# A change to a kernel

A Trainium2 kernel in Tile for eight cores. Each change is traced through the code before it is run; then its result is given, and at the end why.

## The reference

~~~python
import numpy as np
import jax
import jax.numpy as jnp
def _softmax(x, axis=-1):
    return jax.nn.softmax(x, axis=axis)
def _gelu(x):
    return jax.nn.gelu(x, approximate=True)
def _silu(x):
    return jax.nn.silu(x)
def _sigmoid(x):
    return jax.nn.sigmoid(x)
def _layernorm(x, axis=-1, eps=1e-05):
    m = jnp.mean(x, axis=axis, keepdims=True)
    v = jnp.var(x, axis=axis, keepdims=True)
    return (x - m) / jnp.sqrt(v + eps)
def _scatter_add(tgt, idx, src, axis=0):
    return tgt.at[idx].add(src)
def _segment_sum(src, seg, n):
    return jax.ops.segment_sum(src, seg, n)
kernel_name = 'mk_adj_resnorm_d1_adj_r2_84101d'
def setup_float32(seed: int=0):
    np.random.seed(seed)
    _w = jnp.asarray
    def _rec_inputs():
        import jax
        import jax.numpy as jnp
        _gk = jax.random.key(0)
        x = -0.0005207 + 1.001 * jax.random.normal(jax.random.fold_in(_gk, 1), (4096, 128), jnp.float32)
        _a = jax.random.bernoulli(jax.random.fold_in(_gk, 2), 0.00195312, (4096, 4096))
        _a = jnp.logical_or(_a, jnp.swapaxes(_a, -1, -2))
        _a = jnp.logical_or(_a, jnp.eye(4096, dtype=bool))
        _af = _a.astype(jnp.float32)
        _af = _af * jax.random.uniform(jax.random.fold_in(_gk, 3), (4096, 4096), jnp.float32, 0.05, 5.41998)
        adj = _af
        return (x, adj)
    x, adj = _rec_inputs()
    def _L0_gnn_setup():
        import jax, jax.numpy as jnp
        import numpy as np
        N = 4096
        C = 128
        key = jax.random.key(0)
        k1, k2, k3 = jax.random.split(key, 3)
        x = jax.random.normal(k1, (N, C), dtype=jnp.float32)
        evals = jax.random.uniform(k2, (N,), dtype=jnp.float32)
        evecs = jax.random.normal(k3, (N, N), dtype=jnp.float32)
        t = jnp.ones((1,), dtype=jnp.float32)
        return {'x': x, 'evals': evals, 'evecs': evecs, 't': t}
    _L0_gnn_all = _L0_gnn_setup()
    _L0_gnn_in = {k: v for k, v in _L0_gnn_all.items() if k in ('evals', 't')}
    del _L0_gnn_all
    return {'x': x, 'adj': adj, 'L0_gnn_evals': _L0_gnn_in['evals'], 'L0_gnn_t': _L0_gnn_in['t']}
def reference_float32(x, adj, L0_gnn_evals, L0_gnn_t):
    import jax
    import jax.numpy as jnp
    def _L0_gnn_ref(x, evals, evecs, t):
        import jax, jax.numpy as jnp
        import numpy as np
        N = 4096
        C = 128
        t_eff = jnp.clip(t[0], 1e-08, None)
        x_spec = jnp.einsum('nk,nc->kc', evecs, x)
        coefs = jnp.exp(-evals * t_eff)[:, None]
        out = jnp.einsum('nk,kc->nc', evecs, coefs * x_spec)
        return out
    x = _layernorm(x + _L0_gnn_ref(x, L0_gnn_evals, adj, L0_gnn_t), axis=-1)
    return x
_drawn_inputs = setup_float32
def setup_float32(seed=0):
    import zlib
    import numpy as np
    out = dict(_drawn_inputs(seed))
    spreads = {}
    factors = {}
    for name, (base, spread) in spreads.items():
        noise = np.random.default_rng([zlib.crc32(name.encode()), seed]).standard_normal(out[name].shape)
        drawn = base * np.exp(spread * noise) if base else spread * noise
        out[name] = jnp.asarray(drawn.astype(out[name].dtype))
    for name, factor in factors.items():
        out[name] = (out[name] * factor).astype(out[name].dtype)
    return out
def setup_inputs():
    return {k: jnp.asarray(v).astype(jnp.bfloat16) for k, v in setup_float32(0).items()}
def reference(**inputs):
    out = reference_float32(**{k: v.astype(jnp.float32) for k, v in inputs.items()})
    return jax.tree.map(lambda v: v.astype(jnp.bfloat16), out)
~~~

## The kernel

This version passes the check below.

~~~python
from concourse import mybir, bass
from concourse import masks
from concourse.libnrt import PhysicalAddress, get_dma_mask_from_physical, logical_to_physical_core_id
FP32 = mybir.dt.float32
BF16 = mybir.dt.bfloat16
ACT = mybir.ActivationFunctionType
ALU = mybir.AluOpType
ET = mybir.EngineType
def input_shard_spec():
    return {
        "x": ("core_a", None),
        "adj": ("core_a", ("core_b", "hbm")),
        "L0_gnn_evals": (("core_b", "hbm"),),
    }
def peer(arm, rank):
    lg = arm.logical - arm.logical % 8 + rank
    phys = logical_to_physical_core_id(lg, arm.node_id_4, trn_type="TRN2")
    return PhysicalAddress.from_phys(phys), get_dma_mask_from_physical(arm.pa.phys, phys)
def engines_of(mask, lo, n):
    found = [e for e in range(16) if mask >> e & 1][lo:lo + n]
    assert len(found) == n
    return sum(1 << e for e in found)
def kernel(tc, ins, outs):
    nc = tc.nc
    x, adj, ev, t = ins["x"], ins["adj"], ins["L0_gnn_evals"], ins["L0_gnn_t"]
    out = outs[0]
    PSUM = bass.MemoryType.PSUM
    with (
        tc.tile_pool(name="big", bufs=1) as big,
        tc.tile_pool(name="ps_x", bufs=2, space=PSUM) as ps_x,
        tc.tile_pool(name="ps_y", bufs=1, space=PSUM) as ps_y,
        tc.tile_pool(name="ps_o", bufs=1, space=PSUM) as ps_o,
    ):
        xv = x.rearrange("(p j) c -> p j c", p=128)
        av = adj.rearrange("(p j) k -> p j k", p=128)
        pid = nc.sync.partition_id()
        tb = big.tile([4, 1], BF16, name="tb")
        evs = big.tile([4, 256], BF16, name="evs")
        x_sb, a_sb = [], [[None] * 4 for _ in range(4)]
        for g in range(4):
            for jx in range(4):
                at = big.tile([128, 4, 256], BF16, name=f"a{g}_{jx}")
                nc.sync.dma_start(out=at[:], in_=av[:, jx * 4:(jx + 1) * 4, g * 256:(g + 1) * 256])
                a_sb[g][jx] = at
                if g == 0:
                    xt = big.tile([128, 4, 128], BF16, name=f"x{jx}")
                    nc.sync.dma_start(out=xt[:], in_=xv[:, jx * 4:(jx + 1) * 4, :])
                    x_sb.append(xt)
                if g == 0 and jx == 1:
                    nc.scalar.dma_start(out=evs[:], in_=ev.rearrange("(g k) -> g k", g=4))
                    nc.scalar.dma_start(out=tb[:], in_=t[:].unsqueeze(0).broadcast_to([4, 1]))
        xr = big.tile([128, 512], BF16, name="xr")
        xrv = x.rearrange("(a m j) c -> m a (j c)", a=4, m=128)
        nc.sync.dma_start(out=xr[:], in_=xrv[:, bass.ds(pid % 4, 1), :].squeeze(1))
        ident = big.tile([128, 128], BF16, name="ident")
        masks.make_identity(nc, ident[:])
        sel = big.tile([128, 4, 4, 32], BF16, name="sel")
        nc.gpsimd.memset(sel[:], 0.0)
        nc.gpsimd.affine_select(out=sel[:], in_=sel[:], compare_op=ALU.not_equal, fill=1.0,
                                base=0, pattern=[[-32, 4], [0, 4], [-1, 32]], channel_multiplier=1)
        selv = sel[:].rearrange("p q a b -> p q (a b)")
        identf = big.tile([4, 4], FP32, name="identf")
        nc.gpsimd.tensor_copy(identf[:], ident[0:4, 0:4])
        mine = [big.tile([128, 2, 128], BF16, name=f"mine{g}") for g in range(4)]
        theirs = [big.tile([128, 2, 128], BF16, name=f"theirs{g}") for g in range(4)]
        both = [big.tile([128, 2, 128], BF16, name=f"both{g}") for g in range(4)]
        yrep = [[big.tile([128, 2, 2, 128], BF16, name=f"yrep{g}_{b}") for b in range(2)] for g in range(4)]
        T = [big.tile([128, 4, 4, 32, 4], FP32, name=f"T{g}") for g in range(4)]
        part = [big.tile([128, 4, 256], BF16, name=f"part{w}") for w in range(2)]
        recv = [big.tile([128, 4, 256], BF16, name=f"recv{w}") for w in range(2)]
        every = [big.tile([128, 8, 256], BF16, name=f"every{w}") for w in range(2)]
        res = [big.tile([128, 256], BF16, name=f"res{w}") for w in range(2)]
        coef = big.tile([128, 2, 4], FP32, name="coef")
        o_ps = [ps_o.tile([128, 4, 128], FP32, name=f"o{a}") for a in range(4)]
        xs_ps = [None] * 4
        with (
            tc.manual_schedule(engines={ET.PE, ET.DVE, ET.Activation}),
            tc.collective(replica_groups=[list(range(8))], shared_outs=[*(th[:] for th in theirs), *(r[:] for r in recv), *(e[:] for e in every)], sems=8) as cc,
        ):
            zero = big.tile([128, 512], BF16, name="zero")
            nc.vector.memset(zero[:], 0.0)
            eps = big.tile([128, 1], FP32, name="eps")
            nc.vector.memset(eps[:], 1e-5)
            def warm(n):
                wp = ps_y.tile([128, 512], FP32, name="yA")
                for _ in range(n):
                    nc.tensor.matmul(wp[:], lhsT=zero[:, 0:128], rhs=zero[:], start=True, stop=True)
            def s1(g, jx):
                if jx == 0:
                    xs_ps[g] = ps_x.tile([128, 2, 128], FP32, name="xs")
                for J in range(4):
                    for e in range(2):
                        nc.tensor.matmul(xs_ps[g][:, e, :], lhsT=a_sb[g][jx][:, J, e::2], rhs=x_sb[jx][:, J, :],
                                         start=(jx == 0 and J == 0 and e == 0), stop=(jx == 3 and J == 3), skip_group_check=True)
                src = a_sb[g][jx][:].rearrange("p j k -> p (j k)").bitcast(FP32).rearrange("p (j q i) -> p j q i", j=4, q=4)
                nc.vector.transpose(T[g][:, :, :, :, jx], src)
            def exchange(g):
                nc.scalar.activation(out=mine[g][:, 0, :], in_=xs_ps[g][:, 0, :], func=ACT.Copy, scale=coef[:, 0, g:g + 1])
                nc.scalar.activation(out=mine[g][:, 1, :], in_=xs_ps[g][:, 1, :], func=ACT.Copy, scale=coef[:, 1, g:g + 1])
                for arm in tc.SwitchCoreId([ET.Pool], n=256):
                    pa, mask = peer(arm, arm.logical % 8 ^ 4)
                    cc.remote_dma(theirs[g][:], mine[g][:], remote_sem=cc.sems[g], pid=pa.pnc, routing_id=pa.rid,
                                  dma_engine_mask=engines_of(mask, 0, 8))
                cc.wait_inc(cc.sems[g], 8, acquire=[theirs[g][:]])
            def replicate(g):
                y = [ps_y.tile([128, 2, 2, 128], FP32, name=n) for n in ("yA", "yB")]
                nc.vector.tensor_add(both[g][:], mine[g][:], theirs[g][:])
                for qq in range(4):
                    nc.tensor.matmul(y[qq // 2][:, qq % 2, :, :].rearrange("p e c -> p (e c)"), lhsT=selv[:, qq, :],
                                     rhs=both[g][:].rearrange("p e c -> p (e c)"), start=True, stop=True)
                nc.vector.tensor_copy(yrep[g][0][:], y[0][:])
                nc.scalar.copy(yrep[g][1][:], y[1][:])
            def s2(g, J):
                for qq in range(4):
                    for e in range(2):
                        for a in range(4):
                            rows = slice(32 * a, 32 * a + 32)
                            w = T[g][rows, J, qq, :, :].rearrange("p m n -> p (m n)").bitcast(BF16)
                            nc.tensor.matmul(o_ps[a][:, J, :], lhsT=w[:, e::2], rhs=yrep[g][qq // 2][rows, qq % 2, e, :],
                                             start=(g == 0 and J == 0 and qq == 0 and e == 0), stop=(g == 3 and qq == 3 and e == 1),
                                             tile_position=(32 * a, 0), skip_group_check=True)
            warm(8)
            s1(0, 0)
            s1(0, 1)
            tf = big.tile([4, 1], FP32, name="tf")
            nc.vector.tensor_scalar(out=tf[:], in0=tb[:], scalar1=1e-8, scalar2=None, op0=ALU.max)
            et = big.tile([4, 256], FP32, name="et")
            nc.vector.tensor_scalar(out=et[:], in0=evs[:], scalar1=tf[:], scalar2=None, op0=ALU.mult)
            ex = big.tile([4, 256], FP32, name="ex")
            nc.scalar.activation(out=ex[:], in_=et[:], func=ACT.Exp, scale=-1.0)
            cps = ps_y.tile([128, 2, 4], FP32, name="yB")
            for e in range(2):
                nc.tensor.matmul(cps[:, e, :], lhsT=ex[:, e::2], rhs=identf[:], start=True, stop=True)
            nc.vector.tensor_copy(coef[:], cps[:])
            dummy = big.tile([4, 256], FP32, name="dummy")
            nc.scalar.activation(out=dummy[:], in_=ex[:], func=ACT.Sqrt)
            s1(0, 2)
            s1(0, 3)
            exchange(0)
            for jx in range(4):
                s1(1, jx)
            exchange(1)
            for jx in range(3):
                s1(2, jx)
            replicate(0)
            s1(2, 3)
            exchange(2)
            s2(0, 0)
            s1(3, 0)
            s2(0, 1)
            s1(3, 1)
            s2(0, 2)
            s1(3, 2)
            replicate(1)
            s2(0, 3)
            s1(3, 3)
            exchange(3)
            s2(1, 0)
            s2(1, 1)
            replicate(2)
            s2(1, 2)
            s2(1, 3)
            s2(2, 0)
            s2(2, 1)
            replicate(3)
            s2(2, 2)
            s2(2, 3)
            def evac(w):
                for a in range(4):
                    src, dst = o_ps[a][:, 2 * w:2 * w + 2, :].rearrange("p j c -> p (j c)"), part[w][:, a, :]
                    if a % 2 == 0:
                        nc.vector.tensor_copy(dst, src)
                    else:
                        nc.scalar.copy(dst, src)
                for arm in tc.SwitchCoreId([ET.Pool], n=256):
                    me = arm.logical % 8
                    sends = []
                    for a in range(4):
                        pa, mask = peer(arm, me - me % 4 + a)
                        sends.append(bass.RemoteDMATransfer(
                            dma_engine_mask=engines_of(mask, 4 * a, 4), srcs=[part[w][:, a, :]],
                            dsts=[bass.Dst(recv[w][:, me % 4, :], rid=pa.rid, pnc=pa.pnc, write_sem=cc.sems[4 + w].sem)]))
                    cc.remote_dma_fused(sends)
            ov = out.rearrange("(r m j) c -> m r (j c)", r=8, m=128)
            def finish(w, n):
                acc = ps_x.tile([128, 2, 128], FP32, name="xs")
                af = acc[:].rearrange("p j c -> p (j c)")
                nc.tensor.matmul(af, lhsT=ident[:], rhs=xr[:, 256 * w:256 * w + 256], start=True, stop=False)
                warm(n)
                cc.wait_inc(cc.sems[4 + w], 16, acquire=[recv[w][:]])
                for s in range(4):
                    nc.tensor.matmul(af, lhsT=ident[:], rhs=recv[w][:, s, :], start=False, stop=(s == 3))
                st = big.tile([128, 2, 6], FP32, name=f"st{w}")
                mv = big.tile([128, 2, 2], FP32, name=f"mv{w}")
                rs = big.tile([128, 2], FP32, name=f"rs{w}")
                nb = big.tile([128, 1], FP32, name=f"nb{w}")
                for J in range(2):
                    nc.vector.bn_stats(st[:, J, :], acc[:, J, :])
                for J in range(2):
                    nc.vector.bn_aggr(mv[:, J, :], st[:, J, :])
                nc.scalar.activation(out=rs[:], in_=mv[:, :, 1], func=ACT.Sqrt, bias=eps[:])
                nc.vector.reciprocal(rs[:], rs[:])
                nc.vector.scalar_tensor_tensor(out=nb[:], in0=mv[:, 1, 0:1], scalar=-1.0, in1=rs[:, 1:2], op0=ALU.mult, op1=ALU.mult)
                nc.scalar.activation(out=res[w][:, 128:256], in_=acc[:, 1, :], func=ACT.Identity, scale=rs[:, 1:2], bias=nb[:])
                nc.vector.tensor_scalar(out=res[w][:, 0:128], in0=acc[:, 0, :], scalar1=mv[:, 0, 0:1],
                                        scalar2=rs[:, 0:1], op0=ALU.subtract, op1=ALU.mult)
                for arm in tc.SwitchCoreId([ET.Pool, ET.SP], n=256):
                    me = arm.logical % 8
                    if me == 0:
                        nc.sync.dma_start(out=ov[:, 0, 256 * w:256 * w + 256], in_=res[w][:])
                        cc.wait_inc(cc.sems[6 + w], 3 * 16 + 4 * 8, acquire=[every[w][:]])
                        nc.sync.dma_start(out=ov[:, 1:8, 256 * w:256 * w + 256], in_=every[w][:, 1:8, :])
                    else:
                        pa, mask = peer(arm, 0)
                        n = 16 if me < 4 else 8
                        cc.remote_dma(every[w][:, me, :], res[w][:], remote_sem=cc.sems[6 + w], pid=pa.pnc, routing_id=pa.rid,
                                      dma_engine_mask=engines_of(mask, 0, n))
            s2(3, 0)
            s2(3, 1)
            evac(0)
            s2(3, 2)
            s2(3, 3)
            evac(1)
            finish(0, 3)
            finish(1, 0)
~~~

## The check

Each version is built for the chip and then run in the instruction-level simulator with its race detector on. The run must end, and the outputs must be finite and agree with the reference within bounds. A version can fail by a data race, a semaphore race, a deadlock, NaN or inf, wrong values, a read of memory that it has not written, or a refusal by the build. The simulator fills memory that was never written with NaN and refuses most reads of bytes that still belong to an earlier tile. Tile gives a tile its slot at its first write; tiles of one tag take their slots in the order in which the code first writes them, while other ready work may be reordered; a deadlock over slots is found when the kernel is built.

## Change 1, to the kernel above

~~~diff
--- before.py
+++ after.py
@@ -27,6 +27,7 @@
     PSUM = bass.MemoryType.PSUM
     with (
         tc.tile_pool(name="big", bufs=1) as big,
+        tc.tile_pool(name="stream", bufs=6) as stream,
         tc.tile_pool(name="ps_x", bufs=2, space=PSUM) as ps_x,
         tc.tile_pool(name="ps_y", bufs=1, space=PSUM) as ps_y,
         tc.tile_pool(name="ps_o", bufs=1, space=PSUM) as ps_o,
@@ -36,29 +37,26 @@
         pid = nc.sync.partition_id()
         tb = big.tile([4, 1], BF16, name="tb")
         evs = big.tile([4, 256], BF16, name="evs")
-        x_sb, a_sb = [], [[None] * 4 for _ in range(4)]
-        for g in range(4):
-            for jx in range(4):
-                at = big.tile([128, 4, 256], BF16, name=f"a{g}_{jx}")
-                nc.sync.dma_start(out=at[:], in_=av[:, jx * 4:(jx + 1) * 4, g * 256:(g + 1) * 256])
-                a_sb[g][jx] = at
-                if g == 0:
-                    xt = big.tile([128, 4, 128], BF16, name=f"x{jx}")
-                    nc.sync.dma_start(out=xt[:], in_=xv[:, jx * 4:(jx + 1) * 4, :])
-                    x_sb.append(xt)
-                if g == 0 and jx == 1:
-                    nc.scalar.dma_start(out=evs[:], in_=ev.rearrange("(g k) -> g k", g=4))
-                    nc.scalar.dma_start(out=tb[:], in_=t[:].unsqueeze(0).broadcast_to([4, 1]))
+        nc.scalar.dma_start(out=evs[:], in_=ev.rearrange("(g k) -> g k", g=4))
+        nc.scalar.dma_start(out=tb[:], in_=t[:].unsqueeze(0).broadcast_to([4, 1]))
+        x_sb, a_sb = [None] * 4, {}
+        def load(g, jx):
+            at = stream.tile([128, 4, 256], BF16, name="a")
+            nc.sync.dma_start(out=at[:], in_=av[:, jx * 4:(jx + 1) * 4, g * 256:(g + 1) * 256])
+            a_sb[g, jx] = at
+            if g == 0:
+                x_sb[jx] = big.tile([128, 4, 128], BF16, name=f"x{jx}")
+                nc.sync.dma_start(out=x_sb[jx][:], in_=xv[:, jx * 4:(jx + 1) * 4, :])
         xr = big.tile([128, 512], BF16, name="xr")
         xrv = x.rearrange("(a m j) c -> m a (j c)", a=4, m=128)
-        nc.sync.dma_start(out=xr[:], in_=xrv[:, bass.ds(pid % 4, 1), :].squeeze(1))
         ident = big.tile([128, 128], BF16, name="ident")
         masks.make_identity(nc, ident[:])
-        sel = big.tile([128, 4, 4, 32], BF16, name="sel")
+        sel = big.tile([128, 4, 32], BF16, name="sel")
         nc.gpsimd.memset(sel[:], 0.0)
-        nc.gpsimd.affine_select(out=sel[:], in_=sel[:], compare_op=ALU.not_equal, fill=1.0,
-                                base=0, pattern=[[-32, 4], [0, 4], [-1, 32]], channel_multiplier=1)
-        selv = sel[:].rearrange("p q a b -> p q (a b)")
+        for q in range(4):
+            nc.gpsimd.affine_select(out=sel[:], in_=sel[:], compare_op=ALU.not_equal, fill=1.0,
+                                    base=-32 * q, pattern=[[0, 4], [-1, 32]], channel_multiplier=1)
+        selv = sel[:].rearrange("p a b -> p (a b)")
         identf = big.tile([4, 4], FP32, name="identf")
         nc.gpsimd.tensor_copy(identf[:], ident[0:4, 0:4])
         mine = [big.tile([128, 2, 128], BF16, name=f"mine{g}") for g in range(4)]
@@ -66,16 +64,20 @@
         both = [big.tile([128, 2, 128], BF16, name=f"both{g}") for g in range(4)]
         yrep = [[big.tile([128, 2, 2, 128], BF16, name=f"yrep{g}_{b}") for b in range(2)] for g in range(4)]
         T = [big.tile([128, 4, 4, 32, 4], FP32, name=f"T{g}") for g in range(4)]
-        part = [big.tile([128, 4, 256], BF16, name=f"part{w}") for w in range(2)]
-        recv = [big.tile([128, 4, 256], BF16, name=f"recv{w}") for w in range(2)]
-        every = [big.tile([128, 8, 256], BF16, name=f"every{w}") for w in range(2)]
-        res = [big.tile([128, 256], BF16, name=f"res{w}") for w in range(2)]
+        wave = [(0, 384), (256, 128), (384, 128)]
+        part = [big.tile([128, 4, n], BF16, name=f"part{w}") for w, (_, n) in enumerate(wave)]
+        recv = [big.tile([128, 4, n], BF16, name=f"recv{w}") for w, (_, n) in enumerate(wave)]
+        every = [big.tile([128, 8, 256], BF16, name=f"every{h}") for h in range(2)]
+        res = [big.tile([128, 256], BF16, name=f"res{h}") for h in range(2)]
         coef = big.tile([128, 2, 4], FP32, name="coef")
-        o_ps = [ps_o.tile([128, 4, 128], FP32, name=f"o{a}") for a in range(4)]
         xs_ps = [None] * 4
+        y_ps = [None] * 4
+        def bank_a():
+            return [ps_o.tile([128, 4, 128], FP32, name=f"o{a}") for a in range(4)]
         with (
-            tc.manual_schedule(engines={ET.PE, ET.DVE, ET.Activation}),
-            tc.collective(replica_groups=[list(range(8))], shared_outs=[*(th[:] for th in theirs), *(r[:] for r in recv), *(e[:] for e in every)], sems=8) as cc,
+            tc.manual_schedule(engines={ET.PE, ET.DVE, ET.Activation, ET.Pool}),
+            tc.collective(replica_groups=[list(range(8))], sems=10,
+                          shared_outs=[*(th[:] for th in theirs), *(r[:] for r in recv), *(e[:] for e in every)]) as cc,
         ):
             zero = big.tile([128, 512], BF16, name="zero")
             nc.vector.memset(zero[:], 0.0)
@@ -86,39 +88,117 @@
                 for _ in range(n):
                     nc.tensor.matmul(wp[:], lhsT=zero[:, 0:128], rhs=zero[:], start=True, stop=True)
             def s1(g, jx):
+                load(g, jx)
+                if (g, jx) == (3, 3):
+                    nc.sync.dma_start(out=xr[:], in_=xrv[:, bass.ds(pid % 4, 1), :].squeeze(1))
+                a = a_sb[g, jx]
                 if jx == 0:
                     xs_ps[g] = ps_x.tile([128, 2, 128], FP32, name="xs")
                 for J in range(4):
                     for e in range(2):
-                        nc.tensor.matmul(xs_ps[g][:, e, :], lhsT=a_sb[g][jx][:, J, e::2], rhs=x_sb[jx][:, J, :],
+                        nc.tensor.matmul(xs_ps[g][:, e, :], lhsT=a[:, J, e::2], rhs=x_sb[jx][:, J, :],
                                          start=(jx == 0 and J == 0 and e == 0), stop=(jx == 3 and J == 3), skip_group_check=True)
-                src = a_sb[g][jx][:].rearrange("p j k -> p (j k)").bitcast(FP32).rearrange("p (j q i) -> p j q i", j=4, q=4)
+                src = a[:].rearrange("p j k -> p (j k)").bitcast(FP32).rearrange("p (j q i) -> p j q i", j=4, q=4)
                 nc.vector.transpose(T[g][:, :, :, :, jx], src)
             def exchange(g):
                 nc.scalar.activation(out=mine[g][:, 0, :], in_=xs_ps[g][:, 0, :], func=ACT.Copy, scale=coef[:, 0, g:g + 1])
-                nc.scalar.activation(out=mine[g][:, 1, :], in_=xs_ps[g][:, 1, :], func=ACT.Copy, scale=coef[:, 1, g:g + 1])
+                if g < 3:
+                    nc.scalar.activation(out=mine[g][:, 1, :], in_=xs_ps[g][:, 1, :], func=ACT.Copy, scale=coef[:, 1, g:g + 1])
+                else:
+                    nc.vector.tensor_scalar(out=mine[g][:, 1, :], in0=xs_ps[g][:, 1, :], scalar1=coef[:, 1, g:g + 1], scalar2=None, op0=ALU.mult)
                 for arm in tc.SwitchCoreId([ET.Pool], n=256):
                     pa, mask = peer(arm, arm.logical % 8 ^ 4)
                     cc.remote_dma(theirs[g][:], mine[g][:], remote_sem=cc.sems[g], pid=pa.pnc, routing_id=pa.rid,
                                   dma_engine_mask=engines_of(mask, 0, 8))
                 cc.wait_inc(cc.sems[g], 8, acquire=[theirs[g][:]])
-            def replicate(g):
-                y = [ps_y.tile([128, 2, 2, 128], FP32, name=n) for n in ("yA", "yB")]
-                nc.vector.tensor_add(both[g][:], mine[g][:], theirs[g][:])
-                for qq in range(4):
-                    nc.tensor.matmul(y[qq // 2][:, qq % 2, :, :].rearrange("p e c -> p (e c)"), lhsT=selv[:, qq, :],
-                                     rhs=both[g][:].rearrange("p e c -> p (e c)"), start=True, stop=True)
-                nc.vector.tensor_copy(yrep[g][0][:], y[0][:])
-                nc.scalar.copy(yrep[g][1][:], y[1][:])
-            def s2(g, J):
+                if g < 3:
+                    nc.gpsimd.tensor_add(both[g][:], mine[g][:], theirs[g][:])
+            def spread(g, src, first, last):
+                if first:
+                    y_ps[g] = [ps_y.tile([128, 2, 256], FP32, name=n) for n in ("yA", "yB")]
+                for h in range(2):
+                    for b in range(2):
+                        rows = slice(64 * h + 32 * b, 64 * h + 32 * b + 32)
+                        nc.tensor.matmul(y_ps[g][b][:, h, :], lhsT=selv[rows, :], rhs=src[rows, :, :].rearrange("p e c -> p (e c)"),
+                                         start=(first and h == 0), stop=last, tile_position=(64 * h + 32 * b, 0), skip_group_check=True)
+                if last:
+                    for b in range(2):
+                        dst = yrep[g][b][:].rearrange("p h e c -> p h (e c)")
+                        if g == 3 and b == 0:
+                            nc.vector.tensor_copy(dst, y_ps[g][b][:])
+                        else:
+                            nc.scalar.copy(dst, y_ps[g][b][:])
+            def s2(g, J, dst, start, stop):
                 for qq in range(4):
                     for e in range(2):
                         for a in range(4):
                             rows = slice(32 * a, 32 * a + 32)
                             w = T[g][rows, J, qq, :, :].rearrange("p m n -> p (m n)").bitcast(BF16)
-                            nc.tensor.matmul(o_ps[a][:, J, :], lhsT=w[:, e::2], rhs=yrep[g][qq // 2][rows, qq % 2, e, :],
-                                             start=(g == 0 and J == 0 and qq == 0 and e == 0), stop=(g == 3 and qq == 3 and e == 1),
+                            nc.tensor.matmul(dst[a], lhsT=w[:, e::2], rhs=yrep[g][qq % 2][rows, qq // 2, e, :],
+                                             start=(start and qq == 0 and e == 0), stop=(stop and qq == 3 and e == 1),
                                              tile_position=(32 * a, 0), skip_group_check=True)
+            def reduce(w, srcs):
+                for a in range(4):
+                    if a % 2 == 0:
+                        nc.vector.tensor_copy(part[w][:, a, :], srcs[a])
+                    else:
+                        nc.scalar.copy(part[w][:, a, :], srcs[a])
+                lo, n = wave[w]
+                for arm in tc.SwitchCoreId([ET.Pool], n=256):
+                    me = arm.logical % 8
+                    sends = []
+                    for d in range(1, 4):
+                        a = (me + d) % 4
+                        pa, mask = peer(arm, me - me % 4 + a)
+                        sends.append(bass.RemoteDMATransfer(
+                            dma_engine_mask=engines_of(mask, 5 * (d - 1), 5), srcs=[part[w][:, a, :]],
+                            dsts=[bass.Dst(recv[w][:, me % 4, :], rid=pa.rid, pnc=pa.pnc, write_sem=cc.sems[4 + w].sem)]))
+                    cc.remote_dma_fused(sends)
+                    own = me % 4
+                    if w == 1:
+                        nc.gpsimd.tensor_copy(recv[w][:, own, :], part[w][:, own, :])
+                    else:
+                        nc.gpsimd.tensor_add(recv[w][:, own, :], part[w][:, own, :], xr[:, lo:lo + n])
+            early = big.tile([128, 384], FP32, name="early")
+            def norm(w):
+                lo, n = wave[w]
+                cc.wait_inc(cc.sems[4 + w], 15, acquire=[recv[w][:]])
+                pair = big.tile([128, 2, n], FP32, name=f"pair{w}")
+                tot = early if w == 0 else big.tile([128, n], FP32, name=f"tot{w}")
+                nc.vector.tensor_add(pair[:], recv[w][:, 0:2, :], recv[w][:, 2:4, :])
+                nc.vector.tensor_add(tot[:], pair[:, 0, :], pair[:, 1, :])
+                if w == 1:
+                    nc.vector.tensor_add(tot[:], tot[:], early[:, 256:384])
+                k = 2 if w == 0 else 1
+                st = big.tile([128, k, 6], FP32, name=f"st{w}")
+                mv = big.tile([128, k, 2], FP32, name=f"mv{w}")
+                rs = big.tile([128, k], FP32, name=f"rs{w}")
+                for J in range(k):
+                    nc.vector.bn_stats(st[:, J, :], tot[:, J * 128:J * 128 + 128])
+                for J in range(k):
+                    nc.vector.bn_aggr(mv[:, J, :], st[:, J, :])
+                nc.scalar.activation(out=rs[:], in_=mv[:, :, 1], func=ACT.Sqrt, bias=eps[:])
+                nc.vector.reciprocal(rs[:], rs[:])
+                h, c0 = (0, 0) if w == 0 else (1, 128 * (w - 1))
+                for J in range(k):
+                    nc.vector.tensor_scalar(out=res[h][:, c0 + J * 128:c0 + J * 128 + 128], in0=tot[:, J * 128:J * 128 + 128],
+                                            scalar1=mv[:, J, 0:1], scalar2=rs[:, J:J + 1], op0=ALU.subtract, op1=ALU.mult)
+            ov = out.rearrange("(r m j) c -> m r (j c)", r=8, m=128)
+            def gather(w):
+                h, c0 = (0, 0) if w == 0 else (1, 128 * (w - 1))
+                n = 256 if w == 0 else 128
+                for arm in tc.SwitchCoreId([ET.Pool, ET.SP], n=256):
+                    me = arm.logical % 8
+                    if me == 0:
+                        if w != 1:
+                            nc.sync.dma_start(out=ov[:, 0, 256 * h:256 * h + 256], in_=res[h][:])
+                        cc.wait_inc(cc.sems[7 + w], 3 * 16 + 4 * 8, acquire=[every[h][:, :, c0:c0 + n]])
+                        if w != 1:
+                            nc.sync.dma_start(out=ov[:, 1:8, 256 * h:256 * h + 256], in_=every[h][:, 1:8, :])
+                    else:
+                        pa, mask = peer(arm, 0)
+                        cc.remote_dma(every[h][:, me, c0:c0 + n], res[h][:, c0:c0 + n], remote_sem=cc.sems[7 + w], pid=pa.pnc,
+                                      routing_id=pa.rid, dma_engine_mask=engines_of(mask, 0, 16 if me < 4 else 8))
             warm(8)
             s1(0, 0)
             s1(0, 1)
@@ -137,89 +217,52 @@
             s1(0, 2)
             s1(0, 3)
             exchange(0)
-            for jx in range(4):
-                s1(1, jx)
+            A = bank_a()
+            def sa(g, J, start=False, stop=False):
+                s2(g, J, [A[a][:, J, :] for a in range(4)], start, stop)
+            s1(1, 0)
+            s1(1, 1)
+            s1(1, 2)
+            spread(0, both[0], True, True)
+            s1(1, 3)
             exchange(1)
-            for jx in range(3):
-                s1(2, jx)
-            replicate(0)
+            sa(0, 0, start=True)
+            s1(2, 0)
+            sa(0, 1)
+            s1(2, 1)
+            s1(2, 2)
+            spread(1, both[1], True, True)
             s1(2, 3)
             exchange(2)
-            s2(0, 0)
+            sa(1, 0)
             s1(3, 0)
-            s2(0, 1)
+            sa(1, 1)
             s1(3, 1)
-            s2(0, 2)
+            sa(0, 2)
             s1(3, 2)
-            replicate(1)
-            s2(0, 3)
+            spread(2, both[2], True, True)
             s1(3, 3)
             exchange(3)
-            s2(1, 0)
-            s2(1, 1)
-            replicate(2)
-            s2(1, 2)
-            s2(1, 3)
-            s2(2, 0)
-            s2(2, 1)
-            replicate(3)
-            s2(2, 2)
-            s2(2, 3)
-            def evac(w):
-                for a in range(4):
-                    src, dst = o_ps[a][:, 2 * w:2 * w + 2, :].rearrange("p j c -> p (j c)"), part[w][:, a, :]
-                    if a % 2 == 0:
-                        nc.vector.tensor_copy(dst, src)
-                    else:
-                        nc.scalar.copy(dst, src)
-                for arm in tc.SwitchCoreId([ET.Pool], n=256):
-                    me = arm.logical % 8
-                    sends = []
-                    for a in range(4):
-                        pa, mask = peer(arm, me - me % 4 + a)
-                        sends.append(bass.RemoteDMATransfer(
-                            dma_engine_mask=engines_of(mask, 4 * a, 4), srcs=[part[w][:, a, :]],
-                            dsts=[bass.Dst(recv[w][:, me % 4, :], rid=pa.rid, pnc=pa.pnc, write_sem=cc.sems[4 + w].sem)]))
-                    cc.remote_dma_fused(sends)
-            ov = out.rearrange("(r m j) c -> m r (j c)", r=8, m=128)
-            def finish(w, n):
-                acc = ps_x.tile([128, 2, 128], FP32, name="xs")
-                af = acc[:].rearrange("p j c -> p (j c)")
-                nc.tensor.matmul(af, lhsT=ident[:], rhs=xr[:, 256 * w:256 * w + 256], start=True, stop=False)
-                warm(n)
-                cc.wait_inc(cc.sems[4 + w], 16, acquire=[recv[w][:]])
-                for s in range(4):
-                    nc.tensor.matmul(af, lhsT=ident[:], rhs=recv[w][:, s, :], start=False, stop=(s == 3))
-                st = big.tile([128, 2, 6], FP32, name=f"st{w}")
-                mv = big.tile([128, 2, 2], FP32, name=f"mv{w}")
-                rs = big.tile([128, 2], FP32, name=f"rs{w}")
-                nb = big.tile([128, 1], FP32, name=f"nb{w}")
-                for J in range(2):
-                    nc.vector.bn_stats(st[:, J, :], acc[:, J, :])
-                for J in range(2):
-                    nc.vector.bn_aggr(mv[:, J, :], st[:, J, :])
-                nc.scalar.activation(out=rs[:], in_=mv[:, :, 1], func=ACT.Sqrt, bias=eps[:])
-                nc.vector.reciprocal(rs[:], rs[:])
-                nc.vector.scalar_tensor_tensor(out=nb[:], in0=mv[:, 1, 0:1], scalar=-1.0, in1=rs[:, 1:2], op0=ALU.mult, op1=ALU.mult)
-                nc.scalar.activation(out=res[w][:, 128:256], in_=acc[:, 1, :], func=ACT.Identity, scale=rs[:, 1:2], bias=nb[:])
-                nc.vector.tensor_scalar(out=res[w][:, 0:128], in0=acc[:, 0, :], scalar1=mv[:, 0, 0:1],
-                                        scalar2=rs[:, 0:1], op0=ALU.subtract, op1=ALU.mult)
-                for arm in tc.SwitchCoreId([ET.Pool, ET.SP], n=256):
-                    me = arm.logical % 8
-                    if me == 0:
-                        nc.sync.dma_start(out=ov[:, 0, 256 * w:256 * w + 256], in_=res[w][:])
-                        cc.wait_inc(cc.sems[6 + w], 3 * 16 + 4 * 8, acquire=[every[w][:]])
-                        nc.sync.dma_start(out=ov[:, 1:8, 256 * w:256 * w + 256], in_=every[w][:, 1:8, :])
-                    else:
-                        pa, mask = peer(arm, 0)
-                        n = 16 if me < 4 else 8
-                        cc.remote_dma(every[w][:, me, :], res[w][:], remote_sem=cc.sems[6 + w], pid=pa.pnc, routing_id=pa.rid,
-                                      dma_engine_mask=engines_of(mask, 0, n))
-            s2(3, 0)
-            s2(3, 1)
-            evac(0)
-            s2(3, 2)
-            s2(3, 3)
-            evac(1)
-            finish(0, 3)
-            finish(1, 0)
+            spread(3, mine[3], True, False)
+            sa(2, 0)
+            sa(2, 1)
+            sa(1, 2)
+            sa(2, 2, stop=True)
+            spread(3, theirs[3], False, True)
+            sa(3, 0, stop=True)
+            sa(3, 1, stop=True)
+            reduce(0, [A[a][:, 0:3, :].rearrange("p j c -> p (j c)") for a in range(4)])
+            B = [ps_x.tile([128, 2, 128], FP32, name="xs") for _ in range(2)]
+            B += [ps_y.tile([128, 2, 128], FP32, name=n) for n in ("yA", "yB")]
+            s2(3, 2, [b[:, 0, :] for b in B], True, True)
+            reduce(1, [b[:, 0, :] for b in B])
+            A2 = bank_a()
+            for g in range(4):
+                s2(g, 3, [A2[a][:, 3, :] for a in range(4)], g == 0, g == 3)
+            norm(0)
+            gather(0)
+            reduce(2, [A2[a][:, 3, :] for a in range(4)])
+            norm(1)
+            gather(1)
+            norm(2)
+            gather(2)
~~~

### Trace

1. The diff, hunk by hunk.
 - Pool `stream` (tag `a`, six slots) replaces sixteen resident `a{g}_{jx}` tiles. `load` moves into `s1`, and the `xr` load moves to `s1(3, 3)`.
 - `sel` shrinks to [128, 4, 32] and is filled by four `affine_select` calls.
 - `part`/`recv` become three waves of 384, 128 and 128 columns. `every`/`res` keep two halves. Semaphores go from 8 to 10. Pool joins the manual schedule.
 - `exchange(3)` splits its scaling between ACT and DVE. For g<3 Pool computes `both`.
 - `replicate` becomes `spread`: K=32 row-tiled matmuls into `yA`/`yB`, with the `yrep` index turned to `[qq % 2]`, `qq // 2`.
 - `s2` takes its destinations; `reduce`, `norm` and `gather` replace `evac` and `finish`; the call order changes; `A`, `B` and `A2` reuse PSUM tags.

2. Stream slots. Loads (0,0) to (1,1) fill six slots of 4\*256\*2 = 2048 bytes. Load (1,2) reuses the slot of (0,0), whose readers are the eight matmuls and the transpose of `s1(0, 0)`. Load (3,3) is the sixteenth and reuses the slot of (2,1), the tenth. Each slot's readers come earlier in code than the new writer, and none waits on a later load. `x_sb[jx]` is set by `load(0, jx)` before use. No cycle or stale read appears.

3. `sel`. For q=0, `base=0` gives p - i = 0 at p=i; for q=3, p = 96+i. So rows 32q..32q+31 hold four side-by-side identities, and out[m] = src[32q + m%32], the old selection. With q = 2h+b, `spread` puts q in bank b, half h, and `s2` reads `yrep[g][qq % 2][rows, qq // 2, e, :]`. For qq=2 that is b=0, h=1, as written. Values agree.

4. Accumulation coverage. J=0 and J=1 receive g=0,1,2,3 in A. J=2 receives g=0,1,2 in A and g=3 in B. J=3 receives all four g in A2. Start is set at `sa(0, 0, start=True)` only; the first matmuls on columns J=1 and J=2 find cleared bits and overwrite. `norm(1)` adds `early[:, 256:384]`, restoring J=2. `xr` is added in wave 0 (columns 0..383) and wave 2 (384..511), and wave 1 only copies. Each term occurs once.

5. PSUM space and slots: `xs` 2, `yA` 1, `yB` 1, `o0..o3` 4, hence 8 banks. B takes the `xs` slots of g=2 and g=3, released by exchanges 2 and 3, and `yA`/`yB` after the g=3 `yrep` copies. A2 follows the `reduce(0)` copies. The reuse order matches the code, so no slot cycle shows.

6. Does `exchange(3)` let ACT and DVE read one `xs` bank together? They read halves 0 and 1 of a single tile. Tile's bank-level tracking orders two different engines within one tensor, which closes that pair. The SBUF output halves are disjoint.

7. Semaphore counts. In `reduce`, each core sends to d=1,2,3 with five engines, so each core receives 3\*5 = 15, matching `wait_inc(cc.sems[4 + w], 15`. Own slots are written locally by Pool, and remote writes touch the other three. In `gather`, cores 1-3 add 16 and cores 4-7 add 8: 48+32 = 80, the waited value. Indices are 0-3, 4-6 and 7-9, within ten. Whether five engines suit a remote transfer depends on the mask that `get_dma_mask_from_physical` returns, whose code is not shown.

8. Could Pool's in-order stream deadlock? `exchange(g)` sends before its `both` add waits on `theirs[g]`, and the peer does the same. At core 0 a wait in `gather(0)` needs the others' `norm(0)`, which needs only wave-0 sends, issued earlier. `gather(1)` needs wave 1, also sent earlier. No cycle closes.

9. The new row tiling in `spread`. The lines are `rows = slice(64 * h + 32 * b, ...)`, destination `y_ps[g][b][:, h, :]`, and `tile_position=(64 * h + 32 * b, 0)`. Issue order is:
 - h=0,b=0: rows 0-31, bank `yA`, columns 0-255.
 - h=0,b=1: rows 32-63, bank `yB`, columns 0-255.
 - h=1,b=0: rows 64-95, bank `yA`, columns 256-511.
 - h=1,b=1: rows 96-127, bank `yB`, columns 256-511.
 Each tile is [128, 2, 256] FP32 = 2 KiB, exactly one bank, and each output has M=128, so it covers all four quadrants. Thus row tiles 0 and 64 write one bank × quadrant, as do row tiles 32 and 96.

10. Does anything order the two `yA` writes? Both are PE matmuls with no semaphore between them. The Trainium skill's TensorE page says matmuls in distinct row groups run concurrently, starting about 4 ns apart. One 256-column stream takes about 107 ns at 2.4 GHz, so the alternating `yB` matmul delays the third by only a few nanoseconds and does not separate it from the first. In-order completion does not exclude overlap.

11. Is such an overlap allowed on disjoint columns? The skill's PSUM page says different row tiles cannot access one bank at the same time and that software must synchronize them. It reports collisions for two TensorE row tiles in one bank × quadrant. Column halves are no protection, because the unit is the bank. Tile gives a PE pair queue order only, which is insufficient across row tiles. By contrast `s2` uses `dst[a]`, one bank per row tile, and the removed `replicate` used full K=128 matmuls. So the hazard is introduced here.

12. The remaining places. `spread(3, ...)` repeats the pattern twice; its flags are numerically sound, since h=0 clears the bank and h=1 overwrites, then `theirs[3]` accumulates. `norm` reads only SBUF tiles written before it. The `xr` load precedes `reduce`. Pool's new adds read SBUF only, so no PSUM rule is broken.

13. Weighing. Arithmetic, counts, slots and engine waits close. The fault met first is at `spread(0, both[0], True, True)`: two unsynchronized row tiles in one PSUM bank. The forecast is a PSUM bank conflict. The doubt is whether the detector models PE row-tile overlap, or takes the alternation of banks as enough.

Verdict before the run: it fails with a data race (chance of passing: 42 in 100).

### Result

The version failed with a data race.

~~~text
concourse.bass_interp.WorkerRaceCondition: Worker process crashed during simulation: 1 (exit code 1), 5 (exit code 1)
Worker 1 raised bass_rust.PsumBankConflict: PSUM bank conflict (core 0): PE WRITE(yA_555) and the earlier PE WRITE(yA_555) both use PSUM bank 2, partitions 0-31, and nothing orders them: the earlier instruction is PE instruction #132 and engine PE is only synchronized with PE instructions through #82. PSUM collision: two Tensor Engine matmuls from different row tiles (stationary operands at SBUF partitions 0 and 64, tiling mode 32x128) write the same PSUM bank quadrant (partitions 0-127 and 0-127) without ordering. The PE array runs different row tiles of one tiling mode concurrently; on trn2  [cut]
Prior Instruction I-557 :  PE Matmult wait:S[Pool_88]>=9 out=[dt.float32@yA_555_set:[[512, 128], [1, 256]]] in=[dt.bfloat16@both0_145_set:[[256, 32], [1, 256]], dt.bfloat16@sel_121_set:[[128, 32], [1, 128]]] start_tensor_calc=True stop_tensor_calc=True tile_size=(32, 128) tile_position=(0, 0) ldweights=False  layer=timed_kernel
Current Instruction I-559 :  PE Matmult out=[dt.float32@yA_555_set+256:[[512, 128], [1, 256]]] in=[dt.bfloat16@both0_145_set+16384:[[256, 32], [1, 256]], dt.bfloat16@sel_121_set+8192:[[128, 32], [1, 128]]] start_tensor_calc=False stop_tensor_calc=True tile_size=(32, 128) tile_position=(64, 0) ldweights=False  update:S[PE_88]+=3 layer=timed_kernel
Prior Instruction Traceback:
File "kernel.py", line 226, in kernel
spread(0, both[0], True, True)
File "kernel.py", line 122, in spread
nc.tensor.matmul(y_ps[g][b][:, h, :], lhsT=selv[rows, :], rhs=src[rows, :, :].rearrange("p e c -> p (e c)"),
~~~

## Trying a fix

Steps 9 to 11 found it. PE instructions I-557 and I-559, row tiles 0 and 64, write `yA_555` in PSUM bank 2 unordered; the collision text is cut. Row tiles 32 and 96 share `yB`. With two banks available, each can take exactly one row tile.

~~~diff
--- before.py
+++ after.py
@@ -52,10 +52,10 @@
         ident = big.tile([128, 128], BF16, name="ident")
         masks.make_identity(nc, ident[:])
-        sel = big.tile([128, 4, 32], BF16, name="sel")
+        sel = big.tile([128, 2, 4, 32], BF16, name="sel")
         nc.gpsimd.memset(sel[:], 0.0)
-        for q in range(4):
+        for b in range(2):
             nc.gpsimd.affine_select(out=sel[:], in_=sel[:], compare_op=ALU.not_equal, fill=1.0,
-                                    base=-32 * q, pattern=[[0, 4], [-1, 32]], channel_multiplier=1)
-        selv = sel[:].rearrange("p a b -> p (a b)")
+                                    base=-64 * b, pattern=[[-32, 2], [0, 4], [-1, 32]], channel_multiplier=1)
+        selv = sel[:].rearrange("p h a b -> p h (a b)")
         identf = big.tile([4, 4], FP32, name="identf")
         nc.gpsimd.tensor_copy(identf[:], ident[0:4, 0:4])
@@ -119,7 +119,7 @@
                 for h in range(2):
                     for b in range(2):
-                        rows = slice(64 * h + 32 * b, 64 * h + 32 * b + 32)
-                        nc.tensor.matmul(y_ps[g][b][:, h, :], lhsT=selv[rows, :], rhs=src[rows, :, :].rearrange("p e c -> p (e c)"),
-                                         start=(first and h == 0), stop=last, tile_position=(64 * h + 32 * b, 0), skip_group_check=True)
+                        rows = slice(64 * b, 64 * b + 64)
+                        nc.tensor.matmul(y_ps[g][b][:, h, :], lhsT=selv[rows, h, :], rhs=src[rows, :, :].rearrange("p e c -> p (e c)"),
+                                         start=(first and h == 0), stop=last, tile_position=(64 * b, 0), skip_group_check=True)
                 if last:
                     for b in range(2):
@@ -135,5 +135,5 @@
                             rows = slice(32 * a, 32 * a + 32)
                             w = T[g][rows, J, qq, :, :].rearrange("p m n -> p (m n)").bitcast(BF16)
-                            nc.tensor.matmul(dst[a], lhsT=w[:, e::2], rhs=yrep[g][qq % 2][rows, qq // 2, e, :],
+                            nc.tensor.matmul(dst[a], lhsT=w[:, e::2], rhs=yrep[g][qq // 2][rows, qq % 2, e, :],
                                              start=(start and qq == 0 and e == 0), stop=(stop and qq == 3 and e == 1),
                                              tile_position=(32 * a, 0), skip_group_check=True)
~~~

In `spread`, bank `yA` now takes only rows 0-63 and `yB` only rows 64-127, so queue order suffices there within each bank. `sel` picks source block 2*b+h, matching the new `yrep` index, and grows by 256 bytes per partition. The `first` and `h == 0` flags still clear each bank once. New risks are acceptance of 64-row tiles and later faults hidden by the early stop, such as the five-engine sends; a pass is more likely than not. Chance of passing: 74 in 100.

The patched version passed the check.

The run confirms that 64-row tiles are accepted and that giving `yA` row tile 0 and `yB` row tile 64 removes the conflict, in values as well as order; the patched version was not run on a chip. The patch cures the fault. It gives up the split of `spread` into four row tiles for two, so the two matmuls of a bank now follow each other in one row tile.

## Why change 1 failed

The deciding rule is on the Trainium skill's PSUM page: different row tiles must not write one bank at once, software must order them, and disjoint columns do not help. Before the change, `replicate` used matmuls over all 128 rows, so no second row tile wrote its banks; `s2` used four row tiles, each with its own bank. A chip run would be at risk too: the skill reports measured error 1004 for such row-tile pairs, at four or more columns per matmul; these have 256.

The trace in hindsight. The forecast was right, and steps 9 to 11 decided it. Step 4's "only" holds for the tiles of `A` alone: the calls that fill `B` and `A2` set start for their own tiles. Step 7 left the five-engine sends to unseen code, and step 10's overlap within a few nanoseconds is an inference from the skill's issue spacing. The result settles step 13's doubt: the detector does model row tiles of PE, and an intervening `yB` matmul does not count as order. The patched version keeps the `reduce`, `gather` and stream code outside its hunks, so the passes over counts and slots in steps 2, 5, 7 and 8 agree with its simulator run.

To carry over. When a full-height matmul is split into row tiles, list for each PSUM bank the row tiles that write it; two different ones that write the same quadrant with nothing but queue order between them can collide, even on disjoint columns.
